# A change to a kernel

A Trainium2 kernel in raw Bass. Each change is traced through the code before it is run; then its result is given, and at the end why.

## The inputs

The reference program's inputs, by name, type and shape:

~~~text
x: float32 [4, 750, 128]
L0_tok_Wl: float32 [124, 128]
L0_tok_bl: float32 [124]
L0_tok_bias: float32 [128]
L0_tok_Wc: float32 [512, 128, 31]
L0_tok_bc: float32 [512]
L0_tok_W2: float32 [128, 512]
L0_tok_b2: float32 [128]
L0_attn_W_qkv: float32 [128, 192]
L0_attn_W_out: float32 [64, 128]
L0_attn_b_out: float32 [128]
L0_ffn_Wa: float32 [3, 160, 160]
L0_ffn_ba: float32 [3, 160]
L0_ffn_Ws: float32 [3, 160, 160]
L0_ffn_bs: float32 [3, 160]
L1_attn_k: float32 [8, 128, 60, 60]
L1_attn_v: float32 [8, 128, 60, 60]
L1_attn_w_qkvs: float32 [128, 128]
L1_attn_fc_w: float32 [128, 128]
L1_attn_fc_b: float32 [128]
L1_attn_gamma: float32 [128]
L1_attn_beta: float32 [128]
L1_ffn_router_w: float32 [64, 128]
L1_ffn_bias: float32 [64]
L1_ffn_shared_w_gate: float32 [2, 64, 128]
L1_ffn_shared_w_up: float32 [2, 64, 128]
L1_ffn_shared_w_down: float32 [2, 128, 64]
L1_ffn_w_gate: float32 [64, 64, 128]
L1_ffn_w_up: float32 [64, 64, 128]
L1_ffn_w_down: float32 [64, 128, 64]
~~~

## The kernel

This version passes the check below. Parts that the changes do not touch are left out, as marked.

~~~python
from contextlib import ExitStack, contextmanager
import numpy as np
import concourse.bass as bass
from concourse import mybir
F32 = mybir.dt.float32
F16 = mybir.dt.float16
ALU = mybir.AluOpType
ACT = mybir.ActivationFunctionType
AX = mybir.AxisListType.X
B, T_IN, C = 4, 750, 128
HEADS, TAPS = 4, 31
HID = 512
MC = HID // 128
T = T_IN - TAPS + 1
P = 120
R = T // P
HALF = T // 2
LEFT = (TAPS - 1) // 2
WT = 94
WIN = WT + TAPS - 1
NW = 8
GW = 4
TP = NW * WT
KEYS = 7200
KW = 128
KT = KEYS // KW
TAIL = KEYS - KT * KW
CH = 4 * KW
NCH = KEYS // CH
TILES = KT + 1
CHUNKS = NCH + 1
MAXIMA = NCH * R + 1
E, FF, TOPK = 64, 64, 6
CAP = int(B * T * TOPK * 2.0 / E)
PAIRS = E // 2
NSEQ = PAIRS + 1
MT = 480
NMC = B * T // MT
EPS = 1e-5
SELU_SCALE = 1.0507009873554804934193349852946
SELU_ALPHA = 1.6732632423543772848170429916717
W_SCALE = 256.0
X_SCALE = 16.0
A_SCALE = 4.0
NWP = 6
EV, OD = (TAPS + 1) // 2, TAPS // 2
XP = TP // 2
WPIECE = 2 * (EV // 2) * 128
DOWN, ATTN, MIX = "down", "attn", "mix"
MIX_SPAN, ATTN_SPAN = (1, 43), (3, 48)
ATTN_STEPS = ([("stats", 0), ("norm", 0), ("transpose", 0), ("query", 0), ("value", 0), ("score", 0), ("turn", 0)]
              + [x for r in range(R - 1) for x in (("score", r + 1), ("weigh", r), ("turn", r + 1))]
              + [("weigh", R - 1), ("norm", 1), ("norm", 2), ("transpose", 1), ("query", 1)])
LAST_ATTN_STEPS = ATTN_STEPS[1:-4]
MIX_STEPS = ([("logits", 0), ("logits", 1), ("taps", 0), ("taps", 1)]
             + [x for j in range(NW) for x in (("band", j), ("apply", j))] + [("split", 0)])
MIX_ALONE = ([("logits", 0), ("logits", 1), ("high", 0), ("low", 0), ("taps", 0), ("taps", 1), ("high", 1),
              ("low", 1), ("band", 0), ("sums", 0)]
             + [x for j in range(NW - 1) for x in (("band", j + 1), ("apply", j)) + (("sums", 1),) * (j == 4)]
             + [("apply", NW - 1), ("split", 0)])
WEIGHTS_AT = {12 * (m - 1) + at: (what, 2 * m + half) for m in range(1, MC)
              for half in range(2) for at, what in ((4 * half, "high"), (4 * half + 1, "low"), (4 * half + 3, "sums"))}
LONG = {("taps", 1): 4, ("norm", 0): 2, ("norm", 1): 3, ("norm", 2): 3}
NBAND = 6
QUARTERS = 3 * MC * 4
def side_steps(b):
    down = [(DOWN, b - 1, "h", k) for k in range(2)] if b else []
    attn = [(ATTN, b - 1, *x) for x in ATTN_STEPS] if b else []
    mix = [(MIX, b + 1, *x) for x in MIX_STEPS] if b + 1 < B else []
    steps = [(at, (MIX, 0, *x)) for at, x in WEIGHTS_AT.items()] if b == 0 else []
    for row, (first, last) in ((mix, MIX_SPAN), (down + attn, ATTN_SPAN)):
        times = [LONG.get(x[2:], 1) for x in row]
        steps += [(first + sum(times[:n]) * (last - first) // sum(times), x) for n, x in enumerate(row)]
    return sorted(steps, key=lambda x: x[0])
def layer_order(b):
    steps = side_steps(b)
    for i in range(QUARTERS):
        yield i // 12, i // 4 % 3, i % 4, [x for at, x in steps if at == i]
def shared_turns():
    turns, left, read = {}, {}, {"act_read": 0, "dve_read": 0}
    steps = [(MIX, 0, *x) for x in MIX_ALONE]
    for b in range(B + 1):
        for x in steps + [(DOWN, B - 1, "h", k) for k in range(2)] * (b == B):
            kind, at, what, k = x
            if what not in ("logits", "band", "apply", "h"):
                continue
            bank = 3
            if kind == MIX and at == 0:
                bank = ((1, 2) if what == "band" else (3, 0))[k % 2]
            reader = "act_read" if what == "band" else "dve_read"
            read[reader] += 1
            turns[x] = (len(turns) + 1, bank, left.get(bank), read[reader])
            left[bank] = (reader, read[reader])
        steps = [x for _, x in side_steps(b)] if b < B else []
    return turns
SHARED = shared_turns()
PAIR_S = {x: n + 1 for n, x in enumerate([("transpose", 0), ("value", 0)] + [("score", r) for r in range(R)]
                                         + [("transpose", 1)])}
PAIR_T = {x: n + 1 for n, x in enumerate([("query", 0)] + [x for r in range(R) for x in (("turn", r), ("weigh", r))]
                                         + [("query", 1)])}
NS, NT = len(PAIR_S), len(PAIR_T)
EIGHTS = KEYS // KW // 8
FIRST, LAST = 3, EIGHTS - 1
POST_STEPS = [("dve", "sum", 0, 0, 1), ("dve", "stats", 0, 0, 1), ("dve", "gamma", 0, 2, 2),
              ("dve", "beta", 0, 3, 3), ("dve", "add", 0, 4, 4), ("dve", "stats", 1, 5, 5), ("dve", "norm", 0, 6, 6),
              ("pe", "x", 0, 7, 7), ("act", "x", 0, 8, 9), ("pe", "x", 1, 11, 10), ("act", "x", 1, 12, 12),
              ("dve", "low", 0, 13, 13), ("pe", "logits", 0, 15, 13), ("dve", "logits", 0, 16, 15),
              ("act", "exp", 0, 17, 16), ("dve", "exp", 0, 17, 17), ("dve", "top", 0, 18, 18),
              ("dve", "choose", 0, 19, 19), ("dve", "share", 0, 20, 20), ("pe", "place", 0, 23, 20),
              ("dve", "place", 0, 23, 22), ("dve", "gates", 0, 49, 23), ("pe", "gates", 0, 51, 24),
              ("act", "gates", 0, 52, 26), ("dve", "gates", 1, 53, 27), ("pe", "gates", 1, 55, 28),
              ("act", "gates", 1, 56, 30), ("dve", "gates", 2, 56, 31)]
END_STEPS = [("dve", "stats", 0, 0), ("dve", "norm", 0, 2), ("dve", "add", 0, 3), ("dve", "stats", 1, 4),
             ("dve", "norm", 1, 6), ("pe", "x", 0, 7), ("act", "x", 0, 8), ("pe", "x", 1, 11), ("act", "x", 1, 12),
             ("pe", "query", 0, 15), ("act", "query", 0, 16), ("dve", "query", 0, 17),
             ("pe", "query", 1, 19), ("act", "query", 1, 20), ("dve", "query", 1, 21)]
END, POST = "end", "post"
def beside(b, engine=None, tile=None, pair=None):
    steps = [(0, e, t, None, (END, B - 1, what, k)) for e, what, k, t in END_STEPS]
    for n in range(B):
        last = n + 1 == B
        steps += [(n + 1, e, None if last else t, i if last else None, (POST, n, what, k))
                  for e, what, k, t, i in POST_STEPS]
    return [x for n, e, t, i, x in steps if (b is None or n == b) and e == engine
            and (tile is None or t == tile) and (pair is None or i == pair)]
USE = {x: n + 1 for n, x in enumerate(beside(None, "pe"))}
def uses(b, tile):
    return len([0 for n in range(b) for _ in beside(n, "pe")]) + len(
        [0 for n in range(tile) for _ in beside(b, "pe", n)])
class Order:
    def __init__(self, eng, sem):
        self.eng, self.sem, self.base, self.n = eng, sem, 0, 0
    def link(self, ins):
        ins.then_inc(self.sem, 1)
        self.n += 1
        self.eng.wait_ge(self.sem, self.base + self.n)
    @contextmanager
    def loop(self, first, end, per):
        before = self.base + self.n - first * per
        with self.eng.Fori(first, end) as i:
            self.base, self.n = before + i * per, 0
            yield i
            assert self.n == per, f"the body links {self.n} times, not {per}"
        self.base, self.n = before + end * per, 0
class Region:
    def __init__(self, tensor, words):
        self.tensor, self.words, self.at = tensor, words, 0
    def take(self, *shape, dtype=F32):
        n = int(np.prod(shape))
        words = n if dtype == F32 else (n + 1) // 2
        assert self.at + words <= self.words, (self.at + words, self.words)
        piece = self.tensor[:, self.at:self.at + words]
        self.at += words
        if dtype != F32:
            piece = piece.bitcast(dtype)[:, 0:n]
        if len(shape) == 2:
            piece = piece.rearrange("p (a b) -> p a b", a=shape[0])
        if len(shape) == 3:
            piece = piece.rearrange("p (a b c) -> p a b c", a=shape[0], b=shape[1])
        return piece
def tower(nc, d, out):
    ctx = ExitStack()
    with ctx:
        def sb(name, shape, dt=F32):
            return ctx.enter_context(nc.sbuf_tensor(name, shape, dt))
        def sem(name):
            return ctx.enter_context(nc.semaphore(name))
        ps = ctx.enter_context(nc.psum_tensor("ps", [128, 8, 512], F32))
        h = sb("h", [P, B * R, C])
        xres = sb("xres", [P, B * R, C])
        gates = sb("gates", [128, B * T], F16)
        ident = sb("ident", [128, 128])
        ones = sb("ones", [128, 128])
        ones16 = sb("ones16", [128, 128], F16)
        causal = sb("causal", [P, P])
        before = sb("before", [P, P], F16)
        bc_sb = sb("bc_sb", [128, MC])
        tokb = sb("tokb", [128, 1])
        w2_sb = sb("w2_sb", [128, MC, C])
        rows = sb("rows", [P, 6, C])
        rw_sb = sb("rw_sb", [128, E])
        rb_sb = sb("rb_sb", [1, E])
        g0 = sb("g0", [128, 128])
        m0 = sb("m0", [128, 128])
        g1 = sb("g1", [128, 128])
        m1 = sb("m1", [128, 128])
        zrow = sb("zrow", [1, 512], F16)
        carry = sb("carry", [P, E])
        stats = sb("stats", [P, R, 6])
        mv = sb("mv", [P, R, 2])
        rstd = sb("rstd", [P, R])
        vare = sb("vare", [P, R])
        power = sb("power", [P, R])
        eps = sb("eps", [P, R])
        idle = sb("idle", [P, 1])
        mx2 = sb("mx2", [P, 2])
        nm = sb("nm", [P, R])
# ... lines 198 to 200 left out
        KSET = 14720
# ... lines 202 to 222 left out
        gates32 = gates[:, :].bitcast(F32)
        taps = [gates32[0:WT, n * 496:(n + 1) * 496].rearrange("p (a k) -> p a k", k=TAPS) for n in range(2)]
        band = [gates32[0:WT, n * 496:(n + 1) * 496] for n in range(2)]
        xsum = gates32[:, 992:992 + XP]
# ... lines 227 to 287 left out
        msk = region_c.take(R, E, dtype=F16)[0:P]
        gate2 = region_c.take(R, 2 * E)[0:P]
        g_tmp = region_c.take(T, dtype=F16)
        router_end = region_c.at
        shift = [region_c.take(R, P, dtype=F16)[0:P] for _ in range(2)]
        mxk = region_c.take(R, CHUNKS)[0:P]
        assert region_c.at <= keys_at
        region_c.at = 0
        ac = [region_c.take(MT) for _ in range(2)]
        out_cm = region_c.take(MT)
        assert region_c.at <= 2 * T
        region_c.at = router_end
        sg = [region_c.take(MT) for _ in range(2)]
        su = [region_c.take(MT) for _ in range(2)]
        a_hi = [region_c.take(MT, dtype=F16) for _ in range(2)]
        a_lo = [region_c.take(MT, dtype=F16) for _ in range(2)]
        fin = region_c.take(MT // P, C)[0:P]
        band_dram = nc.dram_tensor("band_dram", [WT, NW, HEADS * WIN], F32).ap()
        names = """mix_in const_in ones_ready su_ready dve_own pool_own wprod_ps wprod_sb zero_ready zero_out
            x_in shifted exp_done w_ready band_written ysum_ready y_hi_done y_ready
            shared_full act_read dve_read wc_hi_ready wc_lo_ready wc_sum wc_sum_hi wc_ready
            prod_full prod_free zneg_ready zexp_done z_ready h_ready
            s_full s_free t_full t_free nmax_ready xn_ready var_ready rstd_ready q_hi_done q_done
            post_full post_free
            klo_ready vps_ready vh_ready vl_ready mx_ps mx_free shift_ready
            st_ps p_hi_ready exp_sum lo_ready pv_done acc_ps acc_free wf_done
            shifted_logits logits_exp msk_ready gates_ready gates_hi
            gate_ps up_ps up_free silu_done a_ready a_hi_ready a_lo_ready down_done moe_ps
            out_cm_ready out_ps fin_ready fin_out
            stage""".split()
        s = {n: sem(n) for n in names}
        s_wc = [sem(f"wc_in{u}") for u in range(2)]
        s_band = [sem(f"band_in{u}") for u in range(NBAND)]
        s_kf = [sem(f"kf_in{u}") for u in range(2)]
        s_vf = [sem(f"vf_in{u}") for u in range(2)]
        s_wf = [sem(f"wf_in{u}") for u in range(2)]
        s_tail = sem("tail_in")
        def bank(n, parts=128):
            return ps[0:parts, n]
        def two(n, parts=128):
            return ps[0:parts, n:n + 2, 0:HALF]
        def halves(ap):
            return ap.rearrange("p (a b) -> p a b", a=2)
        def stage_end(eng, n):
            eng.drain()
            eng.sem_inc(s["stage"], 1)
            eng.wait_ge(s["stage"], 5 * n)
        row = HEADS * WIN
        def band_taps(i):
            return bass.AP(tensor=band_dram.tensor, offset=i * row,
                           ap=[[NW * row + 1, WT], [WIN, GW * HEADS], [1, TAPS]])
        def taps_of(n):
            odd = 8 - n % 2
            piece = wc_f[n % 2][:, 0:(8 + odd) * 128].rearrange("p (t c) -> p t c", c=128)
            return piece[:, 0:8], piece[:, 8:8 + odd]
        def attn_banks(b):
            return 4 if b + 1 < B else 0
        def band_buffer(b, j):
            if b == 0:
                return j % NBAND, j // NBAND + 1
            return j % 2, (NW - 1 - j % 2) // NBAND + 1 + NW // 2 * (b - 1) + j // 2 + 1
        def post_bank(b):
            return 5 if b + 1 < B else 7
        def shared(b, what, k, kind=MIX):
            return SHARED[kind, b, what, k][:2]
        mix_loads = [(ident, "ident"), (wl_sb, "WlT"), (bl_sb, "bl"), (mask, "mask"), (tokb, "tok_bias")]
        const_loads = [
            (wq_sb, "WqT"), (wk_sb, "WkT"), (wv_sb, "WvT"), (wo_sb, "Wo"),
            (w1_sb, "W1"), (fc_sb, "fcT"), (bc_sb, "bc"), (w2_sb, "W2T"), (causal, "causal"),
            (before, "before"), (rw_sb, "rwT"), (rb_sb, "rb"),
        ]
        row_loads = ["b2", "bo", "fcb", "gamma", "beta"]
        MIX_IN = 16 * len(mix_loads)
        CONST_IN = 16 * (len(const_loads) + len(row_loads))
        block = ctx.enter_context(nc.Block())
        @block.sync
        def _(sp):
            sp.dma_start(xt, d["xT"][0]).then_inc(s["x_in"], 16)
            for dst, name in mix_loads:
                sp.dma_start(dst[:], d[name]).then_inc(s["mix_in"], 16)
            for dst, name in const_loads:
                sp.dma_start(dst[:], d[name]).then_inc(s["const_in"], 16)
            for n, name in enumerate(row_loads):
                sp.dma_start(rows[:, n, :], d[name].partition_broadcast(P)).then_inc(s["const_in"], 16)
            for b in range(B):
                if b:
                    sp.wait_ge(s["y_ready"], 3 * b)
                    sp.dma_start(xt, d["xT"][b]).then_inc(s["x_in"], 16)
                for j in range(NW):
                    if j == 0:
                        sp.wait_ge(s["band_written"], 32 * (b + 1))
                    depth = 2 if b else NBAND
                    if j >= depth:
                        sp.wait_ge(s["shared_full"], shared(b, "apply", j - depth)[0])
                    u, _ = band_buffer(b, j)
                    sp.dma_start(band[u], band_dram[:, j]).then_inc(s_band[u], 16)
                    sp.dma_start(xw[u], d["xw"][NW * b + j]).then_inc(s_band[u], 16)
            sp.wait_ge(s["y_ready"], 3 * B)
            for b in range(B):
                if b >= 1:
                    sp.wait_ge(s["klo_ready"], 2 + CHUNKS * (b - 1) + 1)
                    sp.wait_ge(s["vps_ready"], 2 + CHUNKS * (b - 1) + 1)
                sp.dma_start(kf_tail, d["k"][b, :, KT * KW:]).then_inc(s_tail, 16)
                sp.dma_start(vf_tail, d["v"][b, :, KT * KW:]).then_inc(s_tail, 16)
                with sp.Fori(0, NCH // 2) as c2:
                    for u in range(2):
                        c = 2 * c2 + u
                        at = bass.ds(sp.snap(c2 * (2 * CH) + u * CH), CH)
                        sp.wait_ge(s["klo_ready"], 2 + CHUNKS * b + c)
                        sp.dma_start(kf[u], d["k"][b, :, at]).then_inc(s_kf[u], 16)
                        sp.wait_ge(s["vps_ready"], 2 + CHUNKS * b + c)
                        sp.dma_start(vf[u], d["v"][b, :, at]).then_inc(s_vf[u], 16)
            sp.wait_ge(s["klo_ready"], 2 + CHUNKS * B)
            sp.wait_ge(s["vps_ready"], 2 + CHUNKS * B)
            sp.wait_ge(s["acc_ps"], B - 1)
            sp.dma_start(sel_sb, d["sel"]).then_inc(s["const_in"], 16)
            for n in range(3 * NWP):
                if n >= 2:
                    sp.wait_ge(s["wf_done"], n - 1)
                sp.dma_start(wf[n % 2], d["experts"][n]).then_inc(s_wf[n % 2], 16)
            stage_end(sp, 1)
            out_t = out.rearrange("b (r p) c -> p (b r) c", p=P)
            with sp.Fori(0, NMC) as c:
                sp.wait_ge(s["fin_ready"], c + 1)
                sp.dma_start(out_t[:, bass.ds(c * (MT // P), MT // P), :], fin).then_inc(s["fin_out"], 16)
            sp.wait_ge(s["fin_out"], 16 * (NMC + 1))
        @block.gpsimd
        def _(pool):
            g = nc.gpsimd
            for name, n in (("klo_ready", 2), ("vps_ready", 2), ("vl_ready", 1), ("mx_free", 1),
                            ("up_free", 2), ("down_done", 2), ("fin_out", 16)):
                if n:
                    pool.sem_inc(s[name], n)
            g.memset(xsum, 0.0).then_inc(s["zero_ready"], 1)
            g.memset(power[:], -0.5)
            g.memset(eps[:], EPS)
            g.memset(carry[:], 0.0)
            g.memset(ones16[:], 1.0)
            g.memset(zrow[:], 0.0)
            g.memset(ones[:], 1.0).then_inc(s["ones_ready"], 1)
            pool.wait_ge(s["mix_in"], MIX_IN)
            for n in range(2):
                pool.dma_start(wc_f[n][:, 0:(2048, 1920)[n % 2]], d["WcT"][n][:, 0:(2048, 1920)[n % 2]]
                               ).then_inc(s_wc[n % 2], 16)
            own = Order(pool, s["pool_own"])
            for n in range(2 * MC):
                m, half = divmod(n, 2)
                e, o = taps_of(n)
                pool.wait_ge(s["wc_lo_ready"], n + 1)
                own.link(g.tensor_tensor(e[:, 0:o.shape[1]], e[:, 0:o.shape[1]], o, ALU.add))
                own.link(g.tensor_scalar(e, e, W_SCALE, None, ALU.mult))
                pool.sem_inc(s["wc_sum"], 1)
                pool.wait_ge(s["wc_sum_hi"], n + 1)
                at = slice(8 * half, 8 * half + 8)
                g.tensor_tensor(wc[2][1][:, m, at], e, wc[2][0][:, m, at], ALU.subtract
                                ).then_inc(s["wc_ready"], 1)
                if n + 2 < 2 * MC:
                    pool.wait_ge(s["wc_ready"], n + 1)
                    w = (2048, 1920)[n % 2]
                    pool.dma_start(wc_f[n % 2][:, 0:w], d["WcT"][n + 2][:, 0:w]).then_inc(s_wc[n % 2], 16)
            def power_of_variance(n):
                pool.wait_ge(s["var_ready"], n)
                own.link(g.tensor_tensor(vare[:], mv[:, :, 1], eps[:], ALU.add))
                g.tensor_tensor(rstd[:], vare[:], power[:], ALU.pow).then_inc(s["rstd_ready"], 1)
            def ones_columns(n):
                g.memset(v_hi[n][:, :, C:C + 1], 1.0)
                g.memset(v_lo[n][:, :, C:C + 1], 0.0)
            for n in range(3 * (B - 1)):
                power_of_variance(n + 1)
            pool.wait_ge(s["prod_full"], 3 * MC * B - 2)
            for b in range(B):
                kh, kl = k_hi[b % 2], k_lo[b % 2]
                if b == 1:
                    ones_columns(b)
                if b >= 2:
                    pool.wait_ge(s["acc_ps"], b - 1)
                pool.wait_ge(s_tail, 32 * (b + 1))
                own.link(g.tensor_copy(kh[:, KT * KW:], kf_tail))
                g.tensor_tensor(kl[:, KT * KW:], kf_tail, kh[:, KT * KW:], ALU.subtract
                                ).then_inc(s["klo_ready"], 1)
                def split(c2, u):
                    at = bass.ds(c2 * (2 * CH) + u * CH, CH)
                    pool.wait_ge(s_kf[u], 16 * ((NCH // 2) * b + c2 + 1))
                    pool.wait_ge(s["ones_ready"], 1)
                    own.link(g.tensor_copy(kh[:, at], kf[u]))
                    g.tensor_tensor(kl[:, at], kf[u], kh[:, at], ALU.subtract).then_inc(s["klo_ready"], 1)
                if b == 0:
                    for c in range(NCH):
                        split(c // 2, c % 2)
                        if c == 1:
                            power_of_variance(3 * (B - 1) + 1)
                            pool.wait_ge(s["prod_full"], 3 * MC * B)
                            ones_columns(0)
                else:
                    for c in range(4):
                        split(c // 2, c % 2)
                        if c % 2 == 0:
                            first = 3 * (B - 1) + 1 if b == 1 else 3 * B + 2 * (b - 2)
                            power_of_variance(first + c // 2 + 1)
                    with own.loop(2, NCH // 2, 2) as c2:
                        for u in range(2):
                            split(c2, u)
            for n in range(2):
                power_of_variance(3 * B + 2 * (B - 2) + n + 1)
            pool.wait_ge(s["acc_ps"], B - 1)
            for n in range(3 * NWP):
                part = slice((n % NWP) * (NSEQ * 128 // NWP), (n % NWP + 1) * (NSEQ * 128 // NWP))
                hi, lo = ((wg_hi, wg_lo), (wu_hi, wu_lo), (wd_hi, wd_lo))[n // NWP]
                pool.wait_ge(s_wf[n % 2], 16 * (n // 2 + 1))
                own.link(g.tensor_scalar(wf[n % 2], wf[n % 2], X_SCALE, None, ALU.mult))
                own.link(g.tensor_copy(hi[:, part], wf[n % 2]))
                g.tensor_tensor(lo[:, part], wf[n % 2], hi[:, part], ALU.subtract).then_inc(s["wf_done"], 1)
            stage_end(pool, 1)
            def low_part(n, u):
                pool.wait_ge(s["a_hi_ready"], n + 1)
                g.tensor_tensor(a_lo[u], ac[u], a_hi[u], ALU.subtract).then_inc(s["a_lo_ready"], 1)
            for n in range(NSEQ):
                low_part(n, n % 2)
                for k in range(2):
                    if (POST, B - 1, "stats", k) in beside(B, "dve", pair=n):
                        power_of_variance(3 * B + 2 * (B - 1) + k + 1)
            with pool.Fori(1, NMC) as c:
                low_part(NSEQ * c, 0)
                with pool.Fori(0, PAIRS // 2) as i:
                    low_part(NSEQ * c + 2 * i + 1, 1)
                    low_part(NSEQ * c + 2 * i + 2, 0)
        @block.scalar
        def _(act):
            a = nc.scalar
            act.wait_ge(s["zero_ready"], 1)
            act.wait_ge(s["mix_in"], MIX_IN)
            for n in range(2):
                act.dma_start(band_dram.rearrange("p i (a n) -> p i a n", a=2)[:, :, n],
                              xsum[0:WT, 0:HEADS * WIN // 2].unsqueeze(1).broadcast_to((WT, NW, HEADS * WIN // 2))
                              ).then_inc(s["zero_out"], 16)
            def mix(b, what, k):
                if what == "logits":
                    act.wait_ge(s["shifted"], 2 * b + k + 1)
                    a.activation(taps[k], taps[k], ACT.Exp).then_inc(s["exp_done"], 1)
                elif what == "taps":
                    act.wait_ge(s["w_ready"], 2 * b + k + 1)
                    act.dma_start(band_taps(GW * k), taps[k]).then_inc(s["band_written"], 16)
                elif what == "band":
                    turn, bk = shared(b, what, k)
                    act.wait_ge(s["shared_full"], turn)
                    a.activation(bandT[k % 2 * (b == 0)], bank(bk, WIN)[:, 0:HEADS * WT], ACT.Copy
                                 ).then_inc(s["act_read"], 1)
                elif what == "split":
                    act.wait_ge(s["ysum_ready"], b + 1)
                    y = ytmp.rearrange("p (n two) -> p n two", two=2)
                    for n, src in enumerate((y[:, :, 0], y[:, :, 1], xsum)):
                        a.activation(ys[b % 2][n][0], src, ACT.Copy).then_inc(s["y_hi_done"], 1)
                elif what == "high":
                    e, o = taps_of(k)
                    at = 8 * (k % 2)
                    act.wait_ge(s_wc[k % 2], 16 * (k // 2 + 1))
                    a.activation(wc[0][0][:, k // 2, at:at + 8], e, ACT.Copy, scale=W_SCALE)
                    a.activation(wc[1][0][:, k // 2, at:at + o.shape[1]], o, ACT.Copy, scale=W_SCALE
                                 ).then_inc(s["wc_hi_ready"], 1)
                elif what == "sums":
                    act.wait_ge(s["wc_sum"], k + 1)
                    a.activation(wc[2][0][:, k // 2, 8 * (k % 2):8 * (k % 2) + 8], taps_of(k)[0], ACT.Copy
                                 ).then_inc(s["wc_sum_hi"], 1)
            def attn(b, what, k):
                bk = attn_banks(b)
                if (what, k) in PAIR_S and what != "value":
                    if what == "score":
                        act.wait_ge(s["nmax_ready"], R * b + k + 1)
                        n1 = min(k + 1, 3) * P
                        last = a.activation(pr[:, 0:n1], bank(bk, P)[:, 0:n1], ACT.Exp, bias=nm[:, k:k + 1],
                                            accum_out=sums[:, k, 0:1])
                        if k >= 3:
                            last = a.activation(pr[:, HALF:(k + 1) * P], bank(bk + 1, P)[:, 0:(k - 2) * P],
                                                ACT.Exp, bias=nm[:, k:k + 1], accum_out=sums[:, k, 1:2])
                    else:
                        act.wait_ge(s["s_full"], NS * b + PAIR_S[what, k])
                        last = a.activation(halves(yT), two(bk), ACT.Copy)
                    last.then_inc(s["s_free"], 1)
                elif (what, k) == ("query", 0):
                    act.wait_ge(s["t_full"], NT * b + PAIR_T[what, k])
                    a.activation(halves(qg), two(bk + 2), ACT.Copy).then_inc(s["t_free"], 1)
                elif (what, k) == ("query", 1):
                    act.wait_ge(s["t_full"], NT * b + PAIR_T[what, k])
                    a.activation(halves(q_hi[:, b, :]), two(bk + 2), ACT.Copy).then_inc(s["q_hi_done"], 1)
                elif what == "turn":
                    act.wait_ge(s["t_full"], NT * b + PAIR_T[what, k])
                    last = a.activation(prT[:, 0:min(k + 1, 3) * P], bank(bk + 2, P)[:, 0:min(k + 1, 3) * P], ACT.Copy)
                    if k >= 3:
                        last = a.activation(prT[:, HALF:(k + 1) * P], bank(bk + 3, P)[:, 0:(k - 2) * P], ACT.Copy)
                    last.then_inc(s["t_free"], 1)
            def product_done(b, m, p):
                if p:
                    act.wait_ge(s["zneg_ready"], 2 * (MC * b + m) + p)
                    a.activation(zn, zn, ACT.Exp).then_inc(s["zexp_done"], 1)
            act.wait_ge(s["zero_out"], 32)
            for what, k in MIX_ALONE:
                mix(0, what, k)
            act.wait_ge(s["wprod_ps"], 1)
            for n, (dst, scale) in enumerate(((g0, 64 ** -0.5), (m0, 1.0), (g1, C ** -0.5), (m1, 1.0))):
                last = a.activation(dst[:], bank(6)[:, 128 * n:128 * (n + 1)], ACT.Copy, scale=scale)
            last.then_inc(s["wprod_sb"], 1)
            for b in range(B):
                for m, p, quarter, steps in layer_order(b):
                    if quarter == 3:
                        product_done(b, m, p)
                    for kind, at, what, k in steps:
                        if kind == MIX:
                            mix(at, what, k)
                        if kind == ATTN:
                            attn(at, what, k)
            def exponentials(b, t, u, parts=KW):
                act.wait_ge(s["st_ps"], TILES * b + t + 1)
                if not isinstance(t, int) or t > 1:
                    act.wait_ge(s["pv_done"], TILES * b + t - 1)
                elif b:
                    act.wait_ge(s["pv_done"], TILES * b)
                st = two(2 * u, parts)
                a.activation(halves(p_hi[u][0:parts]), st, ACT.Exp).then_inc(s["p_hi_ready"], 1)
                a.activation(st, st, ACT.Exp).then_inc(s["exp_sum"], 1)
            def values_high(b, c, parts=KW):
                n = CHUNKS * b + 1 + c
                act.wait_ge(s["vps_ready"], 2 + n + 1)
                if isinstance(c, int) and c < 0:
                    a.activation(v_hi[b % 2][0:TAIL, KT, 0:C], bank(5, TAIL)[:, 0:C], ACT.Copy
                                 ).then_inc(s["vh_ready"], 1)
                else:
                    act.wait_ge(s["ones_ready"], 1)
                    a.activation(v_hi[b % 2][:, bass.ds(c * 4, 4), 0:C],
                                 bank(5).rearrange("p (t c) -> p t c", c=C), ACT.Copy).then_inc(s["vh_ready"], 1)
            def step(kind, b, what, k):
                (end if kind == END else post)(b, what, k)
            def end(b, what, k):
                half = slice(k * HALF, (k + 1) * HALF)
                act.wait_ge(s["post_full"], USE[END, b, what, k])
                if what == "x":
                    a.activation(xnT[:, half], bank(5)[:, 0:HALF], ACT.Copy).then_inc(s["post_free"], 1)
                else:
                    a.activation(q_hi[:, b, half], bank(5)[:, 0:HALF], ACT.Copy).then_inc(s["q_hi_done"], 1)
            def post(b, what, k):
                bk = post_bank(b)
                half = slice(k * HALF, (k + 1) * HALF)
                if what == "x":
                    act.wait_ge(s["post_full"], USE[POST, b, what, k])
                    a.activation(xnT[:, half], bank(bk)[:, 0:HALF], ACT.Copy)
                    a.activation(q_hi[:, b, half], bank(bk)[:, 0:HALF], ACT.Copy).then_inc(s["post_free"], 1)
                elif what == "exp":
                    act.wait_ge(s["shifted_logits"], b + 1)
                    a.activation(probs[:, :, 0:E], probs[:, :, 0:E], ACT.Exp).then_inc(s["logits_exp"], 1)
                elif what == "gates":
                    act.wait_ge(s["post_full"], USE[POST, b, what, k])
                    a.activation(gates[0:E, b * T + k * HALF:b * T + (k + 1) * HALF], bank(bk, E)[:, 0:HALF], ACT.Copy)
                    a.activation(g_tmp[E:128, half], ps[E:128, bk, 0:HALF], ACT.Copy).then_inc(s["gates_hi"], 1)
            values_high(0, -1)
            for c in range(NCH):
                for what, k in LAST_ATTN_STEPS[2 * c:2 * c + 2]:
                    attn(B - 1, what, k)
                values_high(0, c)
            for b in range(B):
                exponentials(b, 0, 0)
                if b + 1 < B:
                    values_high(b + 1, -1)
                exponentials(b, 1, 1)
                def eight(i, ts=range(8)):
                    for t in ts:
                        exponentials(b, 8 * i + t, t % 2)
                        if t % 4 == 2 and b + 1 < B:
                            values_high(b + 1, 2 * i + t // 4)
                        if isinstance(i, int):
                            for x in beside(b, "act", 8 * i + t):
                                step(*x)
                eight(0, range(2, 8))
                for i in range(1, FIRST):
                    eight(i)
                with act.Fori(FIRST, LAST) as i:
                    eight(i)
                eight(LAST)
                exponentials(b, KT, 0, TAIL)
                for x in beside(b, "act", KT):
                    step(*x)
            stage_end(act, 1)
            def silu(n, u):
                act.wait_ge(s["gate_ps"], n + 1)
                act.wait_ge(s["up_free"], n + 1)
                a.activation(sg[u], bank(3 * u)[:, 0:MT], ACT.Silu, scale=1 / X_SCALE).then_inc(s["silu_done"], 1)
            def high_part(n, u):
                act.wait_ge(s["a_ready"], n + 1)
                act.wait_ge(s["down_done"], n + 1)
                a.activation(a_hi[u], ac[u], ACT.Copy).then_inc(s["a_hi_ready"], 1)
            def chunk_done(c):
                act.wait_ge(s["down_done"], 2 + NSEQ * (c + 1))
                a.activation(out_cm, bank(6)[:, 0:MT], ACT.Copy, scale=1 / (A_SCALE * X_SCALE)
                             ).then_inc(s["out_cm_ready"], 1)
            silu(0, 0)
            for n in range(NSEQ):
                if n + 1 < NSEQ:
                    silu(n + 1, (n + 1) % 2)
                high_part(n, n % 2)
                for x in beside(B, "act", pair=n):
                    step(*x)
            chunk_done(0)
            with act.Fori(1, NMC) as c:
                n0 = NSEQ * c
                silu(n0, 0)
                with act.Fori(0, PAIRS // 2) as i:
                    silu(n0 + 2 * i + 1, 1)
                    high_part(n0 + 2 * i, 0)
                    silu(n0 + 2 * i + 2, 0)
                    high_part(n0 + 2 * i + 1, 1)
                high_part(n0 + PAIRS, 0)
                chunk_done(c)
        @block.vector
        def _(dve):
            v = nc.vector
            own = Order(dve, s["dve_own"])
            dve.wait_ge(s["mix_in"], MIX_IN)
            def mix(b, what, k):
                if what == "logits":
                    turn, bk = shared(b, what, k)
                    dve.wait_ge(s["shared_full"], turn)
                    raw = bank(bk, WT)[:, 0:GW * HEADS * TAPS].rearrange("p (a k) -> p a k", k=TAPS)
                    edge = raw[:, 0:HEADS] if k == 0 else raw[:, (GW - 1) * HEADS:]
                    own.link(v.tensor_tensor(edge, edge, mask[:, k:k + 1, :].broadcast_to((WT, HEADS, TAPS)),
                                             ALU.add))
                    own.link(v.tensor_reduce(wmx, raw, AX, ALU.max))
                    v.tensor_tensor(taps[k], raw, wmx.unsqueeze(2).broadcast_to((WT, GW * HEADS, TAPS)),
                                    ALU.subtract).then_inc(s["shifted"], 1)
                    dve.wait_ge(s["shifted"], 2 * b + k + 1)
                    dve.sem_inc(s["dve_read"], 1)
                elif what == "taps":
                    dve.wait_ge(s["exp_done"], 2 * b + k + 1)
                    own.link(v.tensor_reduce(wsum, taps[k], AX, ALU.add))
                    own.link(v.reciprocal(wrs, wsum))
                    v.tensor_tensor(taps[k], taps[k], wrs.unsqueeze(2).broadcast_to((WT, GW * HEADS, TAPS)),
                                    ALU.mult).then_inc(s["w_ready"], 1)
                elif what == "apply":
                    turn, bk = shared(b, what, k)
                    dve.wait_ge(s["shared_full"], turn)
                    for g in range(HEADS):
                        lo, hi = g * 32, (g + 1) * 32
                        last = v.tensor_scalar(ytmp[lo:hi, k * WT:(k + 1) * WT], ps[lo:hi, bk, g * WT:(g + 1) * WT],
                                               tokb[lo:hi, :], None, ALU.add)
                    own.link(last)
                    dve.sem_inc(s["dve_read"], 1)
                elif what == "split":
                    own.link(v.memset(ytmp[:, T_IN:TP], 0.0))
                    y = ytmp.rearrange("p (n two) -> p n two", two=2)
                    own.link(v.tensor_tensor(xsum[:, 0:XP - 1], y[:, 0:XP - 1, 1], y[:, 1:XP, 0], ALU.add))
                    own.link(v.tensor_copy(xsum[:, XP - 1:XP], y[:, XP - 1:XP, 1]))
                    dve.sem_inc(s["ysum_ready"], 1)
                    for n, src in enumerate((y[:, :, 0], y[:, :, 1], xsum)):
                        dve.wait_ge(s["y_hi_done"], 3 * b + n + 1)
                        v.tensor_tensor(ys[b % 2][n][1], src, ys[b % 2][n][0], ALU.subtract
                                        ).then_inc(s["y_ready"], 1)
                elif what == "low":
                    dve.wait_ge(s["wc_hi_ready"], k + 1)
                    for p, src in enumerate(taps_of(k)):
                        at = slice(8 * (k % 2), 8 * (k % 2) + src.shape[1])
                        last = v.scalar_tensor_tensor(
                            out=wc[p][1][:, k // 2, at].rearrange("p t c -> p (t c)"),
                            in0=src.rearrange("p t c -> p (t c)"), scalar=W_SCALE,
                            in1=wc[p][0][:, k // 2, at].rearrange("p t c -> p (t c)"),
                            op0=ALU.mult, op1=ALU.subtract)
                    last.then_inc(s["wc_lo_ready"], 1)
            def selu(b, m, odd, z):
                n = 2 * (MC * b + m) + odd
                bias = bc_sb[:, m:m + 1]
                v.tensor_scalar(zn, z, bias, 0.0, ALU.add, ALU.min).then_inc(s["zneg_ready"], 1)
                own.link(v.tensor_scalar(z, z, bias, 0.0, ALU.add, ALU.max))
                dve.wait_ge(s["zexp_done"], n + 1)
                own.link(v.tensor_scalar(zn, zn, -1.0, SELU_SCALE * SELU_ALPHA, ALU.add, ALU.mult))
                v.scalar_tensor_tensor(out=zz[:, m, :].rearrange("p (n two) -> p n two", two=2)[:, :, odd], in0=z,
                                       scalar=SELU_SCALE, in1=zn, op0=ALU.mult, op1=ALU.add
                                       ).then_inc(s["z_ready"], 1)
                dve.wait_ge(s["z_ready"], n + 1)
# ... lines 762 to 778 left out
            def down(b, k):
                turn, bk = shared(b, "h", k, DOWN)
                dve.wait_ge(s["shared_full"], turn)
                own.link(v.tensor_tensor(h[:, b * R + 3 * k:b * R + 3 * k + 3, :],
                                         bank(bk, P)[:, 0:3 * C].rearrange("p (r c) -> p r c", c=C),
                                         rows[:, 0:1, :].broadcast_to((P, 3, C)), ALU.add))
                dve.sem_inc(s["dve_read"], 1)
            def statistics(src, n):
                for r in range(R):
                    last = v.bn_stats(stats[:, r, :], src[:, r, :])
                own.link(last)
                v.memset(idle[:], 0.0)
                for r in range(R):
                    last = v.bn_aggr(mv[:, r, :], stats[:, r, :])
                last.then_inc(s["var_ready"], 1)
                dve.wait_ge(s["var_ready"], n)
            def normalise(dst, src, n):
                dve.wait_ge(s["rstd_ready"], n)
                for r in range(R):
                    last = v.tensor_scalar(dst[:, r, :], src[:, r, :], mv[:, r, 0:1], rstd[:, r:r + 1],
                                           ALU.subtract, ALU.mult)
                own.link(last)
            def layer_norm(dst, src, n):
                statistics(src, n)
                normalise(dst, src, n)
            def attn(b, what, k):
# ... lines 805 to 841 left out
                elif (what, k) == ("query", 1):
# ... lines 843 to 845 left out
                    dve.sem_inc(s["q_done"], 1)
            for what, k in MIX_ALONE:
                mix(0, what, k)
            dve.wait_ge(s["const_in"], CONST_IN)
# ... lines 850 to 862 left out
            def low_part(b, t, u, parts=KW):
                dve.wait_ge(s["exp_sum"], TILES * b + t + 1)
                v.tensor_tensor(halves(p_lo[u][0:parts]), two(2 * u, parts), halves(p_hi[u][0:parts]),
                                ALU.subtract).then_inc(s["lo_ready"], 1)
            def maximum_of(b, c, r):
                dve.wait_ge(s["mx_ps"], MAXIMA * b + 1 + R * c + r + 1)
                bk = (7, 6, 4)[r % 3] if b == 0 else 4
                v.tensor_reduce(mxk[:, r, bass.ds(c + 1, 1)], bank(bk, P), AX, ALU.max).then_inc(s["mx_free"], 1)
            def values_low(b, c):
                dve.wait_ge(s["vh_ready"], CHUNKS * b + 1 + c + 1)
                v.tensor_tensor(v_lo[b % 2][:, bass.ds(c * 4, 4), 0:C], bank(5).rearrange("p (t c) -> p t c", c=C),
                                v_hi[b % 2][:, bass.ds(c * 4, 4), 0:C], ALU.subtract).then_inc(s["vl_ready"], 1)
            def prepare(b, c, part):
                for r in ((0, 1), (2,), (3, 4), (5,))[part]:
                    maximum_of(b, c, r)
                if part == 2:
                    values_low(b, c)
            def prepare_tail(b):
                dve.wait_ge(s["vh_ready"], CHUNKS * b + 1)
                v.tensor_tensor(v_lo[b % 2][0:TAIL, KT, 0:C], bank(5, TAIL)[:, 0:C], v_hi[b % 2][0:TAIL, KT, 0:C],
                                ALU.subtract).then_inc(s["vl_ready"], 1)
                dve.wait_ge(s["mx_ps"], MAXIMA * b + 1)
                v.tensor_reduce(mxk[:, :, 0], bank(4, P)[:, 0:R * TAIL].rearrange("p (r k) -> p r k", r=R),
                                AX, ALU.max).then_inc(s["mx_free"], 1)
            def shifts(b):
                dve.wait_ge(s["mx_free"], 1 + MAXIMA * (b + 1))
                own.link(v.tensor_reduce(nm[:], mxk, AX, ALU.max, negate=True))
                for r in range(R):
                    last = v.tensor_scalar(shift[b % 2][:, r, :], ident[0:P, 0:P], nm[:, r:r + 1], None, ALU.mult)
                last.then_inc(s["shift_ready"], 1)
            def step(kind, b, what, k):
                (end if kind == END else post)(b, what, k)
# ... lines 895 to 912 left out
            def post(b, what, k):
# ... lines 914 to 933 left out
                elif what == "norm":
                    normalise(x, y, 3 * B + 2 * b + 2)
                    dve.sem_inc(s["xn_ready"], 1)
                elif what == "low":
                    dve.wait_ge(s["post_free"], USE[POST, b, "x", 1])
                    own.link(v.tensor_tensor(q_lo[:, b, :], xnT, q_hi[:, b, :], ALU.subtract))
                elif what == "logits":
                    dve.wait_ge(s["post_full"], USE[POST, b, what, k])
                    logits = bank(bk, P)[:, 0:R * E].rearrange("p (r e) -> p r e", e=E)
                    own.link(v.tensor_reduce(den[:], logits, AX, ALU.max))
                    own.link(v.tensor_tensor(probs[:, :, 0:E], logits, den[:].unsqueeze(2).broadcast_to((P, R, E)),
                                             ALU.subtract))
                    dve.sem_inc(s["post_free"], 1)
# ... lines 947 to 1007 left out
                def eight(i):
                    for t in range(8):
                        low_part(b, 8 * i + t, t % 2)
                        if b + 1 < B:
                            prepare(b + 1, 2 * i + t // 4, t % 4)
                        if isinstance(i, int):
                            for x in beside(b, "dve", 8 * i + t):
                                step(*x)
# ... lines 1016 to 1048 left out
            def shared_product(n):
                dve.wait_ge(s["silu_done"], n + 1)
                dve.wait_ge(s["up_ps"], n + 1)
                own.link(v.scalar_tensor_tensor(out=ac[0], in0=sg[0], scalar=A_SCALE * 0.5 / X_SCALE,
                                                in1=bank(1)[:, 0:MT], op0=ALU.mult, op1=ALU.mult))
                dve.sem_inc(s["up_free"], 1)
                dve.sem_inc(s["a_ready"], 1)
            def chunk_done(c):
                dve.wait_ge(s["out_ps"], c + 1)
                dve.wait_ge(s["fin_out"], 16 * (c + 1))
                own.link(v.tensor_tensor(fin, bank(7, P).rearrange("p (r c) -> p r c", c=C),
                                         h[:, bass.ds(c * (MT // P), MT // P), :], ALU.add))
                dve.sem_inc(s["fin_ready"], 1)
# ... lines 1062 to 1075 left out
        def _(pe):
            mm = nc.tensor.matmul
            def mix(b, what, k):
                if (MIX, b, what, k) not in SHARED:
                    return
                _, bk, left, _ = SHARED[MIX, b, what, k]
                if what == "logits":
                    pe.wait_ge(s["x_in"], 16 * (b + 1))
                elif what == "band":
                    u, n = band_buffer(b, k)
                    pe.wait_ge(s_band[u], 32 * n)
                elif what == "apply":
                    pe.wait_ge(s["act_read"], SHARED[MIX, b, "band", k][3])
                if left:
                    pe.wait_ge(s[left[0]], left[1])
                if what == "logits":
                    for j in range(GW):
                        o = bank(bk, WT)[:, j * HEADS * TAPS:(j + 1) * HEADS * TAPS]
                        mm(o, xt[:, (GW * k + j) * WT:(GW * k + j + 1) * WT], wl_sb, start=True, stop=False)
                        last = mm(o, ones[0:1, 0:WT], bl_sb, start=False, stop=True)
                elif what == "band":
                    for g in range(HEADS):
                        last = nc.tensor.transpose(bank(bk, WIN)[:, g * WT:(g + 1) * WT],
                                                   band[u][:, g * WIN:(g + 1) * WIN], ident[0:WT, 0:WT])
                else:
                    last = mm(bank(bk)[:, 0:HEADS * WT], xw[band_buffer(b, k)[0]], bandT[k % 2 * (b == 0)], start=True, stop=True)
                last.then_inc(s["shared_full"], 1)
            def down(b, k):
                pe.wait_ge(s["z_ready"], 2 * MC * (b + 1))
                _, bk, left, _ = SHARED[DOWN, b, "h", k]
                pe.wait_ge(s[left[0]], left[1])
                for r in range(3):
                    t = (3 * k + r) * P
                    for m in range(MC):
                        last = mm(bank(bk, P)[:, r * C:(r + 1) * C], zz[:, m, t:t + P], w2_sb[:, m, :],
                                  start=(m == 0), stop=(m == MC - 1))
                last.then_inc(s["shared_full"], 1)
# ... lines 1113 to 1157 left out
            def conv(b, m, p, quarter):
# ... lines 1159 to 1175 left out
                if quarter == 3:
                    last.then_inc(s["prod_full"], 1)
            pe.wait_ge(s["mix_in"], MIX_IN)
            pe.wait_ge(s["ones_ready"], 1)
            for what, k in MIX_ALONE:
                mix(0, what, k)
                if (what, k) == ("logits", 1):
                    pe.wait_ge(s["const_in"], CONST_IN)
                    mm(bank(6)[:, 0:128], wq_sb, wk_sb, start=True, stop=True)
# ... lines 1185 to 1198 left out
            def step(kind, b, what, k):
                (end if kind == END else post)(b, what, k)
# ... lines 1201 to 1213 left out
            def post(b, what, k):
# ... lines 1215 to 1218 left out
                if what == "x":
                    pe.wait_ge(s["xn_ready"], 2 * B + b + 1)
                    for r in range(3):
                        last = nc.tensor.transpose(bank(bk)[:, r * P:(r + 1) * P], xres[:, b * R + 3 * k + r, :],
                                                   ident[0:P, 0:P])
                elif what == "logits":
                    for r in range(R):
                        o = bank(bk, P)[:, r * E:(r + 1) * E]
# ... lines 1227 to 1242 left out
            def project(b, c2, u):
                pe.wait_ge(s_vf[u], 16 * ((NCH // 2) * b + c2 + 1))
                pe.wait_ge(s["vl_ready"], CHUNKS * b + 2 * c2 + u + 2)
                for t in range(4):
                    last = mm(bank(5)[:, t * C:(t + 1) * C], vf[u][:, t * KW:(t + 1) * KW], m1[:],
                              start=True, stop=True)
                last.then_inc(s["vps_ready"], 1)
            def maximum_of(b, c2, u, r):
                pe.wait_ge(s["klo_ready"], 2 + CHUNKS * b + 2 * c2 + u + 2)
                n = MAXIMA * b + 2 + R * (2 * c2 + u) + r - 2 * (b == 0)
                if b or n > 0:
                    pe.wait_ge(s["mx_free"], n)
                bk = (7, 6, 4)[r % 3] if b == 0 else 4
                mm(bank(bk, P), q_hi[:, b, r * P:(r + 1) * P], k_hi[b % 2][:, bass.ds(c2 * (2 * CH) + u * CH, CH)],
                   start=True, stop=True).then_inc(s["mx_ps"], 1)
            def prepare_tail(b):
                pe.wait_ge(s_tail, 32 * (b + 1))
                pe.wait_ge(s["vl_ready"], CHUNKS * b + 1)
                mm(bank(5, TAIL)[:, 0:C], vf_tail, m1[:], start=True, stop=True).then_inc(s["vps_ready"], 1)
                pe.wait_ge(s["klo_ready"], 2 + CHUNKS * b + 1)
                pe.wait_ge(s["mx_free"], MAXIMA * b + 1)
                for r in range(R):
                    last = mm(bank(4, P)[:, r * TAIL:(r + 1) * TAIL], q_hi[:, b, r * P:(r + 1) * P],
                              k_hi[b % 2][:, KT * KW:], start=True, stop=True)
                last.then_inc(s["mx_ps"], 1)
# ... lines 1268 to 1289 left out
                def sums(r):
                    o = (r % 3) * (C + 1)
                    return ps[0:P, 6 + r // 3, o:o + C + 1]
# ... lines 1293 to 1302 left out
            def zero_sums(start):
                for w in range(2):
                    last = mm(bank(6 + w, P)[:, 0:3 * (C + 1)], ones16[0:1, 0:P], zrow[:, 0:3 * (C + 1)],
                              start=start, stop=not start, skip_group_check=True)
                return last
# ... lines 1308 to 1382 left out
            def down(sq, u, n, start=False, stop=False):
                pe.wait_ge(s["a_lo_ready"], n + 1)
                o = bank(6)[:, 0:MT]
                mm(o, wd_hi[:, bass.ds(sq * C, C)], a_hi[u], start=start, stop=False)
                mm(o, wd_hi[:, bass.ds(sq * C, C)], a_lo[u], start=False, stop=False)
                mm(o, wd_lo[:, bass.ds(sq * C, C)], a_hi[u], start=False, stop=stop
                   ).then_inc(s["down_done"], 1)
            def chunk_done(c):
                pe.wait_ge(s["out_cm_ready"], c + 1)
                for r in range(MT // P):
                    last = nc.tensor.transpose(bank(7, P)[:, r * C:(r + 1) * C], out_cm[:, r * P:(r + 1) * P],
                                               ident[:])
                last.then_inc(s["out_ps"], 1)
# ... lines 1396 to 1419 left out
def _pieces(w):
    w = w.reshape(MC, 128, C, TAPS).transpose(0, 2, 3, 1)
    out = np.zeros((2 * MC, C, WPIECE // 128, 128), w.dtype)
    for n in range(2 * MC):
        part = w[n // 2, :, 16 * (n % 2):16 * (n % 2) + 16]
        both = np.concatenate([part[:, 0::2], part[:, 1::2]], axis=1)
        out[n, :, :both.shape[1]] = both
    return out.reshape(2 * MC, C, WPIECE)
# ... lines 1428 to 1458 left out
    def pieces(w):
        return w.reshape(128, NWP, NSEQ * 128 // NWP).transpose(1, 0, 2)
    def projection(shared, experts):
        return pieces(np.concatenate([np.asarray(shared), np.asarray(experts)]).reshape(NSEQ * 128, C).T)
# ... lines 1463 to 1478 left out
def kernel(**inputs):
    import concourse.bacc as bacc
    from concourse.bass_utils import run_bass_kernel_spmd
    arrays = _laid_out(inputs)
    nc = bacc.Bacc("TRN2", target_bir_lowering=False, num_devices=1)
    d = {n: nc.dram_tensor(f"in_{n}", a.shape, mybir.dt.from_np(a.dtype), kind="ExternalInput").ap()
         for n, a in arrays.items()}
    out = nc.dram_tensor("out", (B, T, C), F32, kind="ExternalOutput").ap()
    tower(nc, d, out)
    r = run_bass_kernel_spmd(nc, [{f"in_{n}": a for n, a in arrays.items()}], core_ids=[0])
    return r.results[0]["out"]
~~~

## The check

Each version is built for the chip and then run in the instruction-level simulator with its race detector on. The run must end, and the outputs must be finite and agree with the reference within bounds. A version can fail by a data race, a semaphore race, a deadlock, NaN or inf, wrong values, a read of memory that it has not written, or a refusal by the build. The simulator fills memory that was never written with NaN and refuses most reads of bytes that still belong to an earlier tile. The race detector takes semaphore waits and drains, with what follows from them, as order. Queue order serves between TensorE's matmuls and transposes, except in the row-tile case below; on another engine it does not order a compute instruction's write after an earlier compute instruction's read, whatever the distance. It also counts as data races, when nothing orders them, two engines on one PSUM bank and 32-partition quadrant, reads included; two matmuls from different row tiles of one tiling mode into one bank and quadrant; and two Pool instructions in which different Q7 cores both read or both write the same 16 partitions, the cores being counted from each operand's start partition. A wait on an engine's compute instruction covers its earlier compute instructions. Most reads of SBUF or PSUM bytes last written under another tensor's name are refused, padding included.

## Change 1, to the kernel above

~~~diff
--- before.py
+++ after.py
@@ -54,7 +54,7 @@
 LAST_ATTN_STEPS = ATTN_STEPS[1:-4]
 MIX_STEPS = ([("logits", 0), ("logits", 1), ("taps", 0), ("taps", 1)]
              + [x for j in range(NW) for x in (("band", j), ("apply", j))] + [("split", 0)])
-MIX_ALONE = ([("logits", 0), ("logits", 1), ("high", 0), ("low", 0), ("taps", 0), ("taps", 1), ("high", 1),
+MIX_ALONE = ([("logits", 0), ("logits", 1), ("taps", 0), ("taps", 1), ("high", 0), ("low", 0), ("high", 1),
               ("low", 1), ("band", 0), ("sums", 0)]
              + [x for j in range(NW - 1) for x in (("band", j + 1), ("apply", j)) + (("sums", 1),) * (j == 4)]
              + [("apply", NW - 1), ("split", 0)])
@@ -425,7 +425,7 @@
             g.memset(ones16[:], 1.0)
             g.memset(zrow[:], 0.0)
             g.memset(ones[:], 1.0).then_inc(s["ones_ready"], 1)
-            pool.wait_ge(s["mix_in"], MIX_IN)
+            pool.wait_ge(s["zero_out"], 16)
             for n in range(2):
                 pool.dma_start(wc_f[n][:, 0:(2048, 1920)[n % 2]], d["WcT"][n][:, 0:(2048, 1920)[n % 2]]
                                ).then_inc(s_wc[n % 2], 16)
@@ -525,6 +525,7 @@
                     act.wait_ge(s["shifted"], 2 * b + k + 1)
                     a.activation(taps[k], taps[k], ACT.Exp).then_inc(s["exp_done"], 1)
                 elif what == "taps":
+                    act.wait_ge(s["zero_out"], 32)
                     act.wait_ge(s["w_ready"], 2 * b + k + 1)
                     act.dma_start(band_taps(GW * k), taps[k]).then_inc(s["band_written"], 16)
                 elif what == "band":
@@ -579,7 +580,6 @@
                 if p:
                     act.wait_ge(s["zneg_ready"], 2 * (MC * b + m) + p)
                     a.activation(zn, zn, ACT.Exp).then_inc(s["zexp_done"], 1)
-            act.wait_ge(s["zero_out"], 32)
             for what, k in MIX_ALONE:
                 mix(0, what, k)
             act.wait_ge(s["wprod_ps"], 1)
~~~

### Trace

1. The hunks in diff order:
   - `MIX_ALONE`: `("taps", 0), ("taps", 1)` move ahead of `("high", 0), ("low", 0)`. This touches the step order on ACT, DVE and PE, the buffers `taps`, `wc`, `wc_f`, and `SHARED`.
   - Pool: `wait_ge(s["mix_in"], MIX_IN)` becomes `wait_ge(s["zero_out"], 16)` before the two `wc_f` loads.
   - ACT "taps": gains `wait_ge(s["zero_out"], 32)` before `w_ready` and the `band_taps` DMA.
   - ACT: the same wait is removed from ahead of the `MIX_ALONE` loop.

2. Does the reorder disturb `SHARED`? `shared_turns` skips everything not in `("logits", "band", "apply", "h")`. The kept sequence is still logits 0, logits 1, band 0, band 1, apply 0 and so on, so turns, banks and read counts are unchanged. PE returns at once for the other kinds, and its trigger `("logits", 1)` stays second.

3. Could the new order deadlock?
   - ACT: exp 0, exp 1 (waits `shifted` 1, 2), DMA 0, DMA 1 (waits `w_ready` 1, 2), high 0, high 1.
   - DVE: logits 0, logits 1, taps 0, taps 1 (waits `exp_done` 1, 2), then low 0 (`wc_hi_ready` 1) and low 1 (`wc_hi_ready` 2).
   - Pool waits `wc_lo_ready` 1, then raises `wc_sum` to 1. ACT reaches sums 0 after band 0, which needs PE and the SP load after `band_written` 32. That load needs only the two taps DMAs.

   Every wait has a supplier earlier in the chain, so no cycle forms.

4. Does the DVE order leave a hazard in the small buffers? In taps 1, `own.link(v.tensor_reduce(wsum, ...))` is waited on before `v.reciprocal(wrs, wsum)`, and that wait covers taps 0's multiply, which read `wrs`. The earlier `wsum` reader was itself linked. Low 0 then touches only `wc` and `wc_f`. No hazard remains here.

5. With the early wait gone, can ACT's exp collide with the zero-fill DMAs? They read `xsum`, `gates32[:, 992:992 + 376]`. `taps` occupies words 0 to 991, so the two are disjoint. On the DRAM side, both fills write `band_dram`, as do the taps DMAs, and the skill page on DMA says DMAs on one queue are not ordered without the completion semaphore. The added `act.wait_ge(s["zero_out"], 32)` stands before the first taps DMA, and 32 is the full total of two increments of 16. That closes the DRAM overlap. For b = 1 to 3 the wait is already met. A later write of `xsum`, by DVE "split", follows apply steps that depend on `band_written`, hence on that wait.

6. Does Pool lose the order `mix_in` gave it? The fills are issued by ACT only after `act.wait_ge(s["mix_in"], MIX_IN)`, so any increment of `zero_out` implies it. The lines allocating `wc_f` are left out, but the order Pool had is still implied.

7. Is 16 a sound value for `zero_out`? The increments come from `for n in range(2): act.dma_start(...).then_inc(s["zero_out"], 16)`. ACT issues n = 0 and n = 1 back to back with no wait between, so both are in flight on one semaphore, which climbs 0 to 32. The Trainium skill's DMA page states that each engine's share posts its own +1, that completion is not FIFO per issuing engine, and that two DMAs in flight on one semaphore let the later one's increments fill a count meant for the earlier. So Pool's wait at 16 can be met by DMA 0 alone, DMA 1 alone, or a mix such as 10 + 6. Nothing orders the second DMA's increment against this wait: it may land before or after.

8. Does it matter that Pool needs no data from the fills? It spares a data race, since the following DMAs write `wc_f` from `WcT`. The semaphore fault itself does not depend on data: the wait is still one that different increments can meet.

9. Is the pattern present elsewhere in the printed lines? `s_band` carries two DMAs and is waited at `32 * n`; `s_tail` at `32 * (b + 1)`; `band_written` at 32; `mix_in` at its full total. `s_wc` has one semaphore per buffer, and `wc_ready` separates reuse. Only the new wait stops in the middle of a group.

10. Weighing: order, aliasing and progress close by steps 2 to 6. The remaining fault is the partial wait on `zero_out`, present on every schedule because the two DMAs are never ordered. The forecast is that a semaphore race will be reported at Pool's wait for 16; values and progress would otherwise be expected to hold.

Verdict before the run: it fails with a semaphore race (chance of passing: 6 in 100).

### Result

The version failed with a semaphore race.

~~~text
SemaphoreRace: Pool (I-382) waits for semaphore $109 zero_out >= 16, which can be met by Activation (I-1065) (incremented it to 16) and also by Activation (I-1066) (incremented it to 32): on hardware the wait may pass after either.
~~~

## Trying a fix

Steps 7 and 10 found this fault: Pool's I-382 is the wait for `zero_out` at 16, and Activation's I-1065 and I-1066 are the two fill DMAs, which raise it to 16 and 32. This repair counts both; 32 is the full total, as the wait in ACT "taps" already has it.

~~~diff
--- before.py
+++ after.py
@@ -426,5 +426,5 @@
             g.memset(zrow[:], 0.0)
             g.memset(ones[:], 1.0).then_inc(s["ones_ready"], 1)
-            pool.wait_ge(s["zero_out"], 16)
+            pool.wait_ge(s["zero_out"], 32)
             for n in range(2):
                 pool.dma_start(wc_f[n][:, 0:(2048, 1920)[n % 2]], d["WcT"][n][:, 0:(2048, 1920)[n % 2]]
~~~

At 32 both increments are needed and no later one exists, so the wait has one meaning. ACT issues the fills after `mix_in`, so Pool keeps that order, and neither fill depends on Pool beyond `zero_ready`, raised earlier; no cycle forms. The remaining risk is a second fault hidden behind this one, in the reordered taps, high and low steps or in left-out buffer placement; steps 2 to 5 make it small. Chance of passing: 90 in 100.

The patched version passed the check.

The run confirms that the full total of 32 closes the semaphore race and that the reordered steps hide no second fault in this check; the patched version was not run on a chip. The patch cures the fault. It gives up Pool's start after only 16 counts: the `wc_f` loads now wait for both fills, whose data they do not use. The printed lines show no other wait to mend.

## Why change 1 failed

The deciding rule is the check's own, and the Trainium skill's page on DMA agrees: a wait must not be one that increments with no order between them can meet in turn. Where a wait counts DMA increments, as here, an increment outside the count is safe only when it is ordered after the wait, or after the increments that the wait counts. Before the change, Pool waited for `MIX_IN`, the full total of `mix_in`, and ACT for the full total of `zero_out`.

On a chip the wait could pass with either fill unfinished, but Pool's next instructions are loads into `wc_f` from `d["WcT"]`. They read nothing of the fills, and either increment implies that ACT had passed `MIX_IN`. Harm is therefore unlikely, though the lines that place `wc_f` are left out; not run.

The trace in hindsight. Step 7 decided it.

Step 9 holds for the DMA semaphores in the printed lines. It did not list `const_in`: SP issues 12 `const_loads` and 5 `row_loads` on it, and the waits at `CONST_IN` are the total up to there, which is sound.

The patched version's run bears out steps 3 and 5: the reordered `MIX_ALONE` and ACT's moved wait for 32 build and run clean. Step 6 rested on ACT's printed wait for `MIX_IN` ahead of the fills, and not on the left-out allocation lines for `wc_f`.

To carry over. When a wait is moved onto a semaphore with several DMA increments, check that its value counts every increment that is ordered neither after the wait nor after the increments that the wait counts.
